# A change to a kernel

A Trainium2 kernel in raw Bass. Each change is traced through the code before it is run; then its result is given, and at the end why.

## The inputs

From the reference program:

~~~python
kernel_name = 'mk_hybrid_d1_jaxref_r4_ea9ce1'
~~~

The reference program's inputs, by name, type and shape:

~~~text
L0_attn_a_x: float32 [4, 1024, 512]
L0_attn_a_in_proj_w: float32 [2192, 512]
L0_attn_a_conv_w: float32 [1152, 4]
L0_attn_a_conv_b: float32 [1152]
L0_attn_a_dt_bias: float32 [16]
L0_attn_a_A_log: float32 [16]
L0_attn_a_D: float32 [16]
L0_attn_a_norm_w: float32 [1024]
L0_attn_a_out_proj_w: float32 [512, 1024]
L0_attn_b_in_proj_w: float32 [512, 2368]
L0_attn_b_conv_w: float32 [1280, 4]
L0_attn_b_conv_b: float32 [1280]
L0_attn_b_A_log: float32 [64]
L0_attn_b_D: float32 [64]
L0_attn_b_dt_bias: float32 [64]
L0_attn_b_norm_w: float32 [1024]
L0_attn_b_out_proj_w: float32 [1024, 512]
L0_ffn_in_gamma: float32 [512]
L0_ffn_in_beta: float32 [512]
L0_ffn_agg_w: float32 [512, 512]
L0_ffn_agg_b: float32 [512]
L0_ffn_pn_gamma: float32 [512]
L0_ffn_pn_beta: float32 [512]
L0_ffn_d1_w: float32 [512, 2048]
L0_ffn_d1_b: float32 [2048]
L0_ffn_d2_w: float32 [2048, 512]
L0_ffn_d2_b: float32 [512]
L0_ffn_bc_w: float32 [512, 512]
L0_ffn_bc_b: float32 [512]
L0_ffn_gate_w: float32 [512, 512]
L0_ffn_gate_b: float32 [512]
L0_ffn_out_gamma: float32 [512]
L0_ffn_out_beta: float32 [512]
~~~

## The kernel

This version passes the check below. Parts that the changes do not touch are left out, as marked.

~~~python
from contextlib import ExitStack
import concourse.bass as bass
from concourse import mybir
F32 = mybir.dt.float32
F32R = mybir.dt.float32r
BF16 = mybir.dt.bfloat16
ALU = mybir.AluOpType
ACT = mybir.ActivationFunctionType
P = 128
DM = 512
KD = DM // P
E = 1024
KE = E // P
BATCH, SEQ = 4, 1024
TOK = BATCH * SEQ
SUP = 256
NSUP = TOK // SUP
SUP_PER_BATCH = SEQ // SUP
TAPS = 4
# ... lines 20 to 26 stand in the diff
def clear_signals(nc, signals):
    for s in signals:
        nc.sync.sem_clear(s)
    nc.all_engine_barrier()
class Steps:
    def __init__(self):
        self.base, self.n = 0, 0
# ... lines 34 to 36 left out
    def section(self, base):
        done = self.base + self.n
        self.base, self.n = base, 0
        return done
class Mixer:
    def __init__(self, tag, heads, head_dim, state, eps, gate_scale, conv_scale, gate_first):
        self.tag, self.H, self.HP, self.N = tag, heads, head_dim, state
# ... lines 44 to 50 stand in the diff
def newton_rsqrt(dve, nc, link, r, v, tmp):
    link(nc.vector.tensor_tensor(tmp, r, r, ALU.mult))
    link(nc.vector.tensor_tensor(tmp, tmp, v, ALU.mult))
    link(nc.vector.tensor_scalar(tmp, tmp, -0.5, 1.5, ALU.mult, ALU.add))
    link(nc.vector.tensor_tensor(r, r, tmp, ALU.mult))
def build_constants(nc, ctx):
    def sb(name, shape, dt=F32):
        return ctx.enter_context(nc.sbuf_tensor(name, shape, dt))
    c = {}
    c["ident"] = sb("ident", [P, P])
    c["tri_le"] = sb("tri_le", [P, P])
# ... lines 62 to 76 stand in the diff
        def _(pool):
            k = [0]
            def step(ins):
                ins.then_inc(made, 1)
# ... lines 81 to 126 stand in the diff
    ctx = ExitStack()
    with ctx:
        def sb(name, shape, dt=F32):
            return ctx.enter_context(nc.sbuf_tensor(f"{cfg.tag}_{name}", shape, dt))
        signals = []
        def sig(name):
            signals.append(ctx.enter_context(nc.semaphore(f"{cfg.tag}_{name}")))
            return signals[-1]
# ... lines 135 to 151 left out
        cv = sb("cv", [P, NB, SUP])
        xs = sb("xs", [P, KE, SUP])
        bcs = sb("bcs", [P, 2, SUP])
        z_raw = sb("z_raw", [P, 2, E])
        zs = sb("zs", [P, 2, E])
# ... lines 157 to 170 stand in the diff
        xw = sb("xw", [P, E])
        state = sb("state", [P, E])
# ... lines 173 to 178 left out
        work, seg, ybank = psum["work"], psum["seg"], psum["y"]
# ... lines 180 to 191 left out
        work_full = sig("work_full")
# ... lines 193 to 200 left out
        silu_done = sig("silu_done")
        zs_done = sig("zs_done")
        xt_ready = sig("xt_ready")
        bt_ready = sig("bt_ready")
        aa_ready = sig("aa_ready")
# ... lines 206 to 212 stand in the diff
        kept = sig("kept")
        y1_ready = sig("y1_ready")
        y1x_ready = sig("y1x_ready")
        xw_ready = sig("xw_ready")
# ... lines 217 to 222 stand in the diff
        yy_done = sig("yy_done")
        yz_done = sig("yz_done")
# ... lines 225 to 229 left out
        pro_uses = (["xnT0", "xnT1", "dt"] + [f"blk{b}" for b in range(NB)] + [f"z{k}" for k in range(4)]
                    + [f"xT{k}" for k in range(4)] + ["BT"])
        tile_end = ["yT{j}a", "yT{j}b", "out{j}"]
        fill0 = ["xnT0", "xnT1", "dt"] + [f"blk{b}" for b in range(NB)]
# ... lines 234 to 240 stand in the diff
            steps += ["small1", "state0a", f"ydiag0.{NS - 1}", "state0b", "yT0a", "yT0b", "out0",
                      "yoff1a", "yoff1b"]
            for s in range(NS):
                steps += [f"seg1.{s}"] + ([f"ydiag1.{s - 1}"] if s else [])
            steps += ["state1a", "state1b", f"ydiag1.{NS - 1}"]
# ... lines 246 to 257 left out
        class Section:
# ... lines 259 to 261 left out
            def full(self, name):
                return self.base + self.uses.index(name) + 1
            def bank(self, name):
                return work[self.uses.index(name) % 2]
# ... lines 266 to 275 left out
        def freed(eng, name, i, n):
            if name[:3] == "xnT":
                eng.wait_ge(xnT_ready, FREE + n * 2 + int(name[3]) + 1)
            elif name == "dt":
                eng.wait_ge(raw_ready, FREE + n + 1)
            elif name[:3] == "blk":
                eng.wait_ge(tap_ready, FREE + n * NB + int(name[3:]) + 1)
            elif name[0] == "z":
                eng.wait_ge(z_ready, FREE + n * 4 + int(name[1]) + 1)
            elif name[:2] == "xT":
# ... lines 286 to 291 stand in the diff
                eng.wait_ge(y1_ready, FREE + i * 4 + 2 * int(name[4]) + "ab".index(name[5]) + 1)
            elif name[:5] == "state":
                eng.wait_ge(state_ready, FREE + i * 4 + 2 * int(name[5]) + "ab".index(name[6]) + 1)
            elif name[:2] == "yT":
                eng.wait_ge(yzT_ready, FREE + i * 4 + 2 * int(name[2]) + "ab".index(name[3]) + 1)
            elif name[:3] == "out":
                eng.wait_ge(out_done, FREE + i * 2 + int(name[3]) + 1)
            else:
                raise ValueError(name)
        with nc.Block() as block:
# ... lines 302 to 322 left out
                def step(i, m):
                    if m is not None:
                        load_x(m)
                    sp.wait_ge(stored, STORED + 16 * i)
                    sp.dma_start(x_res[:], xs_src[i]).then_inc(res_loaded, 16)
                    sp.wait_ge(out_done, FREE + 2 * i + 2)
                    sp.dma_start(xs_dst[i], x_res[:]).then_inc(stored, 16)
# ... lines 330 to 336 left out
            def _(pe):
# ... lines 338 to 342 left out
                def use(name, sec):
# ... lines 344 to 350 left out
                    if name[:3] == "xnT":
                        j = int(name[3])
                        pe.wait_ge(xn_ready, FREE + 2 * n + j + 1)
                        for k in range(KD):
                            mm = nc.tensor.transpose(bank[:, k * P:(k + 1) * P], xn[:, j, k * P:(k + 1) * P], ident[:])
                    elif name == "dt":
                        pe.wait_ge(xnT_ready, FREE + 2 * n + 2)
                        for j in range(2):
                            for k in range(KD):
                                mm = nc.tensor.matmul(bank[:, j * H:(j + 1) * H], xnT[:, k, j * P:(j + 1) * P],
                                                      w_in[:, k, cfg.dt_col:cfg.dt_col + H],
                                                      start=(k == 0), stop=(k == KD - 1))
                    elif name[:3] == "blk":
                        col, m = cfg.blocks[int(name[3:])]
                        mm = project(bank[0:m, 0:SUP], col, m, sec)
                    elif name[0] == "z":
                        j, half = divmod(int(name[1]), 2)
                        for k in range(KD):
                            mm = nc.tensor.matmul(bank[:, :], xnT[:, k, j * P:(j + 1) * P],
                                                  w_in[:, k, half * 512:(half + 1) * 512],
                                                  start=(k == 0), stop=(k == KD - 1))
                    elif name[:2] == "xT":
                        j, half = divmod(int(name[2]), 2)
                        pe.wait_ge(silu_done, FREE + 2 * n + 1)
                        for q in range(4):
                            mm = nc.tensor.transpose(bank[:, q * P:(q + 1) * P],
                                                     xs[:, half * 4 + q, j * P:(j + 1) * P], ident[:])
                    elif name == "BT":
                        pe.wait_ge(silu_done, FREE + 2 * n + 2)
# ... lines 380 to 395 stand in the diff
                        mm = nc.tensor.matmul(bank[:, :], bcs[0:N, 1, j * P:(j + 1) * P],
                                              state[0:N, q * 512:(q + 1) * 512], start=True, stop=True)
                    elif name[:5] == "state":
                        j, q = int(name[5]), "ab".index(name[6])
                        pe.wait_ge(xw_ready, FREE + 2 * i + j + 1)
                        mm = nc.tensor.matmul(bank[0:N, :], bt[:, j, :], xw[:, q * 512:(q + 1) * 512],
                                              start=True, stop=True)
                    elif name[:2] == "yT":
                        j, q = int(name[2]), "ab".index(name[3])
                        pe.wait_ge(yz_done, FREE + 2 * i + j + 1)
                        for b in range(4):
                            mm = nc.tensor.transpose(bank[:, b * P:(b + 1) * P],
                                                     yz[:, (q * 4 + b) * P:(q * 4 + b + 1) * P], ident[:])
                    else:
                        j = int(name[3])
                        pe.wait_ge(yzT_ready, FREE + 2 * (2 * i + j) + 2)
                        for k in range(KE):
                            mm = nc.tensor.matmul(bank[:, :], yzT[:, k, :], w_out[:, k, :],
# ... lines 414 to 431 stand in the diff
                    if s == 0:
                        pe.wait_ge(yy_done, FREE + tile)
                    for h in range(8):
                        head = 8 * s + h
                        mm = nc.tensor.matmul(ybank[:, head * HP:(head + 1) * HP], decay[:, s % 2, h, :],
                                              xdt[:, j, head * HP:(head + 1) * HP], start=True, stop=True)
                    mm.then_inc(ydiag_done, 1)
# ... lines 439 to 460 left out
            def _(act):
                steps = Steps()
                def link(ins):
                    ins.then_inc(a_chain, 1)
                    act.wait_ge(a_chain, steps.next())
# ... lines 466 to 504 left out
                def xt_copy(sec, k):
                    j, half = divmod(k, 2)
                    act.wait_ge(work_full, sec.full(f"xT{k}"))
                    if k == 0:
                        act.wait_ge(y1x_ready, FREE + 2 * sec.n)
                        act.wait_ge(xdt_done, FREE + 2 * sec.n)
                    nc.scalar.copy(xt[:, j, half * 512:(half + 1) * 512], sec.bank(f"xT{k}")[:, :]
                                   ).then_inc(xt_ready, 1)
                def bt_copy(sec):
                    act.wait_ge(work_full, sec.full("BT"))
# ... lines 515 to 532 stand in the diff
                    if cfg.gate_first:
                        act.wait_ge(yz_done, FREE + tile + 1)
# ... lines 535 to 537 left out
                    act.wait_ge(y1x_ready, FREE + tile + 1)
                    nc.scalar.activation(skip[:], src[:], ACT.Square, accum_out=ss[:]).then_inc(sq_done, 1)
                def out_rsqrt(sec, j):
# ... lines 541 to 544 left out
                    nc.scalar.activation(rr[:], rr[:], ACT.Exp, scale=-0.5).then_inc(r1_ready, 1)
                def yzT_copy(sec, j, q):
                    tile = 2 * sec.i + j
                    name = f"yT{j}" + "ab"[q]
                    act.wait_ge(work_full, sec.full(name))
                    act.wait_ge(out_done, FREE + tile)
                    nc.scalar.copy(yzT[:, q * 4:(q + 1) * 4, :],
# ... lines 552 to 558 stand in the diff
                            block_copy(sec, b)
                def tile_finish(sec, j):
# ... lines 561 to 564 left out
                def supertile(sec, with_next):
                    if with_next:
# ... lines 567 to 569 left out
                        fill = spread(list(range(NB)), NS)
                    else:
                        fill = [[]] * NS
# ... lines 573 to 619 left out
            def _(dve):
                steps = Steps()
                def link(ins):
                    ins.then_inc(v_chain, 1)
                    dve.wait_ge(v_chain, steps.next())
# ... lines 625 to 656 left out
                def conv_blocks(sec, pair):
                    dve.wait_ge(tap_ready, FREE + sec.n * NB + pair[-1] + 1)
                    for t in range(HALO):
                        for b in pair:
                            m = cfg.blocks[b][1]
                            ins = nc.vector.scalar_tensor_tensor(
# ... lines 663 to 671 left out
                def halo(sec):
# ... lines 673 to 677 left out
                    nc.vector.tensor_scalar(pre[0:N, KE:NB, 0:HALO], pre[0:N, KE:NB, SUP:SUP + HALO], kn, None,
                                            ALU.mult).then_inc(halo_done, 1)
                def keep_column(sec):
                    n = sec.n
                    dve.wait_ge(kept, FREE + n)
                    k = c["keep"][:, n:n + 1] if isinstance(n, int) else c["keep"][:, bass.ds(n, 1)]
                    nc.vector.tensor_scalar(kcol[:], ones[:, 0:1], k, None, ALU.mult).then_inc(kcol_ready, 1)
# ... lines 685 to 692 stand in the diff
                    dve.wait_ge(ydiag_done, FREE + 2 * n * NS)
                    dve.wait_ge(xw_ready, FREE + 2 * n)
                    for j in range(2):
                        dve.wait_ge(xt_ready, FREE + 4 * n + 2 * j + 2)
                        nc.vector.tensor_tensor(xdt[:, j, :].rearrange("p (h q) -> p h q", h=H),
# ... lines 698 to 725 stand in the diff
                        name = f"yoff{j}" + "ab"[q]
                        dve.wait_ge(work_full, sec.full(name))
# ... lines 728 to 745 stand in the diff
                    dve.wait_ge(dec_done, FREE + tile + 1)
                    for q in range(2):
                        name = f"state{j}" + "ab"[q]
                        dve.wait_ge(work_full, sec.full(name))
                        half = state[0:N, q * 512:(q + 1) * 512]
                        nc.vector.tensor_tensor(half, half, sec.bank(name)[0:N, :], ALU.add
                                                ).then_inc(state_ready, 1)
                def gate(sec, j):
                    tile = 2 * sec.i + j
                    dve.wait_ge(ydiag_done, FREE + NS * (tile + 1))
# ... lines 756 to 767 left out
                def out_add(sec, j):
# ... lines 769 to 773 left out
                    dve.wait_ge(work_full, sec.full(f"out{j}"))
                    nc.vector.scalar_tensor_tensor(out=x_res[:, j, :], in0=sec.bank(f"out{j}")[:, :], scalar=rr[:],
# ... lines 776 to 783 stand in the diff
                        fill = spread(list(range(NB)), NS)
                    else:
                        fill = [[]] * NS
                    from_state(sec, 0)
                    for s in range(NS):
                        slot_mult(sec, 0, s)
                        if fill[s]:
                            conv_blocks(sec, fill[s])
# ... lines 792 to 798 stand in the diff
                    for s in range(NS):
# ... lines 800 to 827 left out
                for k in range(KE):
                    ins = nc.vector.tensor_scalar(w_out[:, k, :], w_out[:, k, :], norm_w[:, k:k + 1], None, ALU.mult)
# ... lines 830 to 842 left out
                norm_stats(1)
# ... lines 844 to 850 stand in the diff
                    assert steps.n == per, (steps.n, per)
                steps.section((NSUP - 2) * per + base)
                supertile(last_but_one(), True)
# ... lines 854 to 880 stand in the diff
                    pool.wait_ge(xt_ready, FREE + 4 * i + 2 * j + 2)
                    pool.wait_ge(sq_done, FREE + tile)
                    nc.gpsimd.tensor_tensor(skip[:].rearrange("p (h q) -> p h q", h=H),
                                            xt[:, j, :].rearrange("p (h q) -> p h q", h=H),
                                            d_skip[:].unsqueeze(2).to_broadcast([P, H, HP]), ALU.mult
                                            ).then_inc(p_chain, 1)
                    pool.wait_ge(y1_ready, FREE + 2 * tile + 2)
                    pool.wait_ge(p_chain, tile + 1)
                    nc.gpsimd.tensor_tensor(y1[:], y1[:], skip[:], ALU.add).then_inc(y1x_ready, 1)
                    pool.wait_ge(xdt_done, FREE + tile + 1)
# ... lines 891 to 904 stand in the diff
                    tile_steps(i, 0, None)
                    tile_steps(i, 1, None)
        clear_signals(nc, signals)
def ffn_phase(nc, tag, c, psum, x_src, x_dst, w):
    K_STEPS, HID = 4, 2048
    KH = HID // P
# ... lines 911 to 918 left out
    with ctx:
        def sb(name, shape, dt=F32):
            return ctx.enter_context(nc.sbuf_tensor(f"{tag}_{name}", shape, dt))
        signals = []
        def sig(name):
            signals.append(ctx.enter_context(nc.semaphore(f"{tag}_{name}")))
            return signals[-1]
# ... lines 926 to 930 left out
        rows = {k: sb(f"{k}_row", [P, DM]) for k in ("gate_b", "bc_b", "out_gamma", "out_beta")}
# ... lines 932 to 947 left out
        seg, ybank, work = psum["seg"], psum["y"], psum["work"]
# ... lines 949 to 1009 left out
                def step(b, m):
                    if m is not None:
                        sp.wait_ge(x1_ready, FREE + NT * m)
                        sp.dma_start(x_in[:], src_t[m]).then_inc(x_loaded, 16)
                    sp.wait_ge(stored, STORED + 16 * b)
                    sp.dma_start(x_res[:], src_t[b]).then_inc(res_loaded, 16)
                    sp.wait_ge(done, FREE + NT * b + NT)
                    sp.dma_start(dst_t[b], x_res[:]).then_inc(stored, 16)
# ... lines 1018 to 1113 left out
                def link(ins):
                    ins.then_inc(a_chain, 1)
                    act.wait_ge(a_chain, steps.next())
# ... lines 1117 to 1150 left out
                def step(b, n, m, par):
                    if n is not None:
                        x1T_copy(n, 0)
                        x1T_copy(n, 1)
                    if m is not None:
                        act.wait_ge(var_ready, m + 1)
                        rsqrt(r_in[:], v_in[:], r0_ready)
                    if n is not None:
                        x1T_copy(n, 2)
                    act.wait_ge(var2_ready, b + 1)
                    rsqrt(r_out[:], v_out[:], r2_ready)
                    if n is not None:
                        x1T_copy(n, 3)
                        for t in range(NT):
                            sigmoid(n, 1 - par, t)
                        nc.scalar.preload_act_table_set(EXP_LN_TABLE)
# ... lines 1167 to 1178 left out
                def link(ins):
                    ins.then_inc(v_chain, 1)
                    dve.wait_ge(v_chain, steps.next())
# ... lines 1182 to 1276 left out
                def step(b, n, m, par):
                    if m is not None:
                        statistics(m)
                    if n is not None:
                        add_gate_bias(n, 1 - par, 0)
                    for t in range(NT):
                        dve.wait_ge(gated, FREE + NT * b + t + 1)
                        ins = nc.vector.tensor_tensor(x1[:, at(par, t), :], x1[:, at(par, t), :],
                                                      gate[:, at(par, t), :], ALU.add)
                        if t == NT - 1:
                            link(ins)
                    for t in range(NT):
                        ins = nc.vector.bn_stats(stats2[:, t, :], x1[:, at(par, t), :])
                    link(ins)
                    nc.vector.memset(carrier[:], 0.0)
                    for t in range(NT):
                        ins = nc.vector.bn_aggr(mv2[:, t, :], stats2[:, t, :])
                    link(ins)
                    nc.vector.tensor_scalar(v_out[:], mv2[:, :, 1], EPS, None, ALU.add
                                            ).then_inc(var2_ready, 1)
                    if n is not None:
                        add_gate_bias(n, 1 - par, 1)
                    dve.wait_ge(r2_ready, b + 1)
                    newton_rsqrt(dve, nc, link, r_out[:], v_out[:], t_in[:])
                    for t in range(NT):
                        nc.vector.tensor_scalar(gate[:, at(par, t), :], x1[:, at(par, t), :], mv2[:, t, 0:1],
                                                r_out[:, t:t + 1], ALU.subtract, ALU.mult).then_inc(normed, 1)
                    if n is not None:
                        add_gate_bias(n, 1 - par, 2)
                    if m is not None:
                        scale_in(m)
                        dve.wait_ge(normed, NT * b + NT)
                        for t in range(NT):
                            make_x1(m, par, t)
                    if n is not None:
                        add_gate_bias(n, 1 - par, 3)
                    for t in range(NT):
                        dve.wait_ge(scaled, NT * b + t + 1)
                        dve.wait_ge(res_beta, NT * b + t + 1)
                        nc.vector.tensor_tensor(x_res[:, t, :], x_res[:, t, :], gate[:, at(par, t), :], ALU.add
                                                ).then_inc(done, 1)
# ... lines 1318 to 1331 left out
                def step(b, par):
                    for t in range(NT):
                        pool.wait_ge(gate_ready, NT * b + t + 1)
                        nc.gpsimd.tensor_tensor(gate[:, at(par, t), :], gate[:, at(par, t), :], msg[:], ALU.mult
                                                ).then_inc(gated, 1)
                    pool.wait_ge(res_loaded, 16 * b + 16)
                    for t in range(NT):
                        nc.gpsimd.tensor_tensor(x_res[:, t, :], x_res[:, t, :], rows["out_beta"][:], ALU.add
                                                ).then_inc(res_beta, 1)
                    for t in range(NT):
                        pool.wait_ge(normed, NT * b + t + 1)
                        nc.gpsimd.tensor_tensor(gate[:, at(par, t), :], gate[:, at(par, t), :], rows["out_gamma"][:],
                                                ALU.mult).then_inc(scaled, 1)
# ... lines 1345 to 1352 left out
def build(nc, out, **a):
# ... lines 1354 to 1362 left out
    with ExitStack() as ctx:
        psum = {
            "work": [ctx.enter_context(nc.psum_tensor(f"work{k}", [P, 512], F32)) for k in range(2)],
            "seg": [ctx.enter_context(nc.psum_tensor(f"seg{k}", [P, 1024], F32)) for k in range(2)],
            "y": ctx.enter_context(nc.psum_tensor("y", [P, 1024], F32)),
# ... lines 1368 to 1398 left out
~~~

## The check

Each version is built for the chip and then run in the instruction-level simulator with its race detector on. The run must end, and the outputs must be finite and agree with the reference within bounds. A version can fail by a data race, a semaphore race, a deadlock, NaN or inf, wrong values, a read of memory that it has not written, or a refusal by the build. The simulator fills memory that was never written with NaN and refuses most reads of bytes that still belong to an earlier tile. The race detector takes semaphore waits and drains, with what follows from them, as order. Queue order serves between TensorE's matmuls and transposes, except in the row-tile case below; on another engine it does not order a compute instruction's write after an earlier compute instruction's read, whatever the distance. It also counts as data races, when nothing orders them, two engines on one PSUM bank and 32-partition quadrant, reads included; two matmuls from different row tiles of one tiling mode into one bank and quadrant; and two Pool instructions in which different Q7 cores both read or both write the same 16 partitions, the cores being counted from each operand's start partition. A wait on an engine's compute instruction covers its earlier compute instructions. Most reads of SBUF or PSUM bytes last written under another tensor's name are refused, padding included.

## Change 1, to the kernel above

~~~diff
--- before.py
+++ after.py
@@ -20,7 +20,6 @@
 HALO = TAPS - 1
 LN_EPS = 1e-5
 FLOOR = -104.0
-MASKED = -30000.0
 FREE = 2
 EXP_LN_TABLE = "natural_log_exp_and_others"
 STORED = 16
@@ -44,7 +43,8 @@
         self.eps, self.gate_scale, self.conv_scale, self.gate_first = eps, gate_scale, conv_scale, gate_first
         self.groups = heads // 4
         self.slots = self.groups // 2
-        self.chunks = max(1, self.groups // 4)
+        self.sets = max(1, heads // 32)
+        self.rows = min(P, 4 * heads)
         self.blocks = [(E + b * P, P) for b in range(KE)] + [(2 * E, state), (2 * E + state, state)]
         self.dt_col = 2 * E + 2 * state
         self.proj = self.dt_col + heads
@@ -62,15 +62,15 @@
     c["tri_gt"] = sb("tri_gt", [P, P])
     c["ones"] = sb("ones", [P, P])
     c["mean_w"] = sb("mean_w", [P, P])
-    c["ident_bf"] = sb("ident_bf", [P, P], BF16)
-    c["masked_bf"] = sb("masked_bf", [P, 4, P], BF16)
-    c["in_group"] = sb("in_group", [P, 16])
-    c["in_head"] = sb("in_head", [P, 4])
+    c["of_head"] = sb("of_head", [P, 8])
+    c["low_row"], c["sign_row"] = sb("low_row", [P, 1]), sb("sign_row", [P, 1])
+    c["l_row"], c["s_row"] = sb("l_row", [P, 1]), sb("s_row", [P, 1])
     c["keep"] = sb("keep", [P, NSUP + 1])
-    c["lhs"] = [sb("lhs_hi", [P, 16, P], F32R), sb("lhs_lo", [P, 16, P], F32R)]
-    c["rhs"] = [sb("rhs_hi", [P, 4, P], F32R), sb("rhs_lo", [P, 4, P], F32R)]
-    grp = sb("grp", [P, 2, 16])
-    hd = sb("hd", [P, 4, 32])
+    c["lhs"] = sb("lhs", [P, 2, P], F32R)
+    c["rhs"] = [sb("rhs0", [P, 8, P], F32R), sb("rhs1", [P, 8, P], F32R)]
+    hd = sb("hd", [P, 8, 16])
+    low = sb("low", [P, 8, 8])
+    lrow = sb("lrow", [P, 16, 4])
     made, built = (ctx.enter_context(nc.semaphore(n)) for n in ("const_made", "const_built"))
     with nc.Block() as block:
         @block.gpsimd
@@ -81,46 +81,42 @@
                 k[0] += 1
                 pool.wait_ge(made, k[0])
             for t, v in (("ident", 0.0), ("tri_le", 1.0), ("tri_gt", 1.0), ("ones", 1.0), ("mean_w", 1.0 / DM),
-                         ("ident_bf", 0.0), ("masked_bf", 0.0), ("keep", 1.0)):
+                         ("keep", 1.0)):
                 step(nc.gpsimd.memset(c[t][:], v))
-            step(nc.gpsimd.memset(grp[:], 1.0))
-            step(nc.gpsimd.memset(hd[:], 0.0))
+            for t in (hd, low, lrow):
+                step(nc.gpsimd.memset(t[:], 0.0))
             step(nc.gpsimd.affine_select(out=c["ident"][:], in_=c["ident"][:], compare_op=ALU.not_equal, fill=1.0,
                                          base=0, pattern=[[-1, P]], channel_multiplier=1))
-            step(nc.gpsimd.affine_select(out=c["ident_bf"][:], in_=c["ident_bf"][:], compare_op=ALU.not_equal,
-                                         fill=1.0, base=0, pattern=[[-1, P]], channel_multiplier=1))
             step(nc.gpsimd.affine_select(out=c["tri_le"][:], in_=c["tri_le"][:], compare_op=ALU.is_ge, fill=0.0,
                                          base=0, pattern=[[1, P]], channel_multiplier=-1))
             step(nc.gpsimd.affine_select(out=c["tri_gt"][:], in_=c["tri_gt"][:], compare_op=ALU.is_gt, fill=0.0,
                                          base=0, pattern=[[-1, P]], channel_multiplier=1))
-            step(nc.gpsimd.affine_select(out=c["masked_bf"][:], in_=c["masked_bf"][:], compare_op=ALU.is_ge,
-                                         fill=MASKED, base=0, pattern=[[0, 4], [1, P]], channel_multiplier=-1))
-            step(nc.gpsimd.affine_select(out=grp[:], in_=grp[:], compare_op=ALU.is_ge, fill=0.0,
-                                         base=0, pattern=[[-64, 2], [-4, 16]], channel_multiplier=1))
-            step(nc.gpsimd.affine_select(out=grp[:], in_=grp[:], compare_op=ALU.is_ge, fill=0.0,
-                                         base=3, pattern=[[64, 2], [4, 16]], channel_multiplier=-1))
             step(nc.gpsimd.affine_select(out=hd[:], in_=hd[:], compare_op=ALU.not_equal, fill=1.0,
-                                         base=0, pattern=[[-1, 4], [-4, 32]], channel_multiplier=1))
+                                         base=0, pattern=[[-1, 8], [-8, 16]], channel_multiplier=1))
+            step(nc.gpsimd.affine_select(out=low[:], in_=low[:], compare_op=ALU.not_equal, fill=1.0,
+                                         base=-8, pattern=[[-1, 8], [-16, 8]], channel_multiplier=1))
+            step(nc.gpsimd.affine_select(out=lrow[:], in_=lrow[:], compare_op=ALU.not_equal, fill=1.0,
+                                         base=0, pattern=[[-1, 16], [-32, 4]], channel_multiplier=1))
             for b in range(BATCH):
                 step(nc.gpsimd.memset(c["keep"][:, b * SUP_PER_BATCH:b * SUP_PER_BATCH + 1], 0.0))
             c["steps"] = k[0]
         @block.vector
         def _(dve):
             dve.wait_ge(made, c["steps"])
-            nc.vector.tensor_tensor(c["in_group"][:], grp[:, 0], grp[:, 1], ALU.add).then_inc(built, 1)
-            nc.vector.tensor_reduce(c["in_head"][:], hd[:], mybir.AxisListType.X, ALU.add).then_inc(built, 1)
-            dve.wait_ge(built, 2)
-            for part in range(2):
-                nc.vector.tensor_copy(c["lhs"][part][0:64], c["in_group"][0:64].unsqueeze(2).to_broadcast([64, 16, P])
-                                      ).then_inc(built, 1)
-                nc.vector.tensor_copy(c["rhs"][part][64:P], c["in_head"][64:P].unsqueeze(2).to_broadcast([64, 4, P])
-                                      ).then_inc(built, 1)
-            dve.wait_ge(built, 6)
+            nc.vector.tensor_reduce(c["of_head"][:], hd[:], mybir.AxisListType.X, ALU.add).then_inc(built, 1)
+            nc.vector.tensor_reduce(c["low_row"][:], low[:].rearrange("p a b -> p (a b)"), mybir.AxisListType.X, ALU.add
+                                    ).then_inc(built, 1)
+            nc.vector.tensor_reduce(c["l_row"][:], lrow[:].rearrange("p a b -> p (a b)"), mybir.AxisListType.X, ALU.add
+                                    ).then_inc(built, 1)
+            dve.wait_ge(built, 3)
+            nc.vector.tensor_scalar(c["sign_row"][:], c["low_row"][:], -2.0, 1.0, ALU.mult, ALU.add).then_inc(built, 1)
+            nc.vector.tensor_scalar(c["s_row"][:], c["l_row"][:], -1.0, 1.0, ALU.mult, ALU.add).then_inc(built, 1)
+            dve.wait_ge(built, 5)
     return c
 def mixer_phase(nc, cfg, c, mem, psum, x_src, x_dst, w):
-    H, HP, N, NS, G = cfg.H, cfg.HP, cfg.N, cfg.slots, cfg.groups
+    H, HP, N, NS = cfg.H, cfg.HP, cfg.N, cfg.slots
     NB = len(cfg.blocks)
-    CHG = G // cfg.chunks
+    NSET, R = cfg.sets, cfg.rows
     ident, tri_le, tri_gt, ones = c["ident"], c["tri_le"], c["tri_gt"], c["ones"]
     xs_src = x_src.rearrange("(s j p) d -> s p j d", p=P, j=2)
     xs_dst = x_dst.rearrange("(s j p) d -> s p j d", p=P, j=2)
@@ -157,14 +153,15 @@
         raw, sp_e = sb("raw", [P, 2, H]), sb("sp_e", [P, 2, H])
         dt = sb("dt", [P, 2, H])
         a_step = sb("a_step", [P, 2, H])
-        aa = sb("aa", [P, 2, P])
+        aa = sb("aa", [P, 2, NS, 4, 8])
         xt = sb("xt", [P, 2, E])
         bt = sb("bt", [P, 2, N])
         xdt = sb("xdt", [P, 2, E])
-        cs3 = sb("cs3", [P, 3, H])
-        e3 = sb("e3", [P, 3, H])
-        gt = sb("gt", [P, P])
-        hi, lo = sb("hi", [P, P], F32R), sb("lo", [P, P], F32R)
+        cs3 = sb("cs3", [P, 3, 2, H])
+        e3 = sb("e3", [P, 3, 2, H])
+        gt = sb("gt", [P, 2, P])
+        hi = sb("hi", [P, NSET, P], F32R)
+        parts, l_side = sb("parts", [P, NSET, P]), sb("l_side", [P, NSET, P])
         decay = sb("decay", [P, 2, 8, P])
         y1 = sb("y1", [P, E])
         skip = sb("skip", [P, E])
@@ -206,7 +203,9 @@
         xdt_done = sig("xdt_done")
         cs3_ready = sig("cs3_ready")
         hilo_ready = sig("hilo_ready")
-        rhs_ready = sig("rhs_ready")
+        gt_ready = sig("gt_ready")
+        l_side_ready = sig("l_side_ready")
+        rhs_ready = [sig("rhs0_ready"), sig("rhs1_ready")]
         lhs_ready = sig("lhs_ready")
         e3_ready = sig("e3_ready")
         kcol_ready = sig("kcol_ready")
@@ -217,6 +216,7 @@
         dec_done = sig("dec_done")
         state_ready = sig("state_ready")
         seg_full = sig("seg_full")
+        relu_done = sig("relu_done")
         exp_done = sig("exp_done")
         m_ready = sig("m_ready")
         ydiag_done = sig("ydiag_done")
@@ -234,7 +234,7 @@
         def spread(names, slots):
             return [names[len(names) * s // slots:len(names) * (s + 1) // slots] for s in range(slots)]
         def schedule(with_next):
-            steps = ["small0"] + (["xnT0", "xnT1", "dt"] if with_next else []) + ["yoff0a", "yoff0b"]
+            steps = ["sums", "GT", "small0"] + (["xnT0", "xnT1", "dt"] if with_next else []) + ["yoff0a", "yoff0b"]
             fill = spread(fill0[3:], NS) if with_next else [[]] * NS
             for s in range(NS):
                 steps += [f"seg0.{s}"] + fill[s] + ([f"ydiag0.{s - 1}"] if s else [])
@@ -286,6 +286,10 @@
                 eng.wait_ge(xt_ready, FREE + n * 4 + int(name[2]) + 1)
             elif name == "BT":
                 eng.wait_ge(bt_ready, FREE + n + 1)
+            elif name == "sums":
+                eng.wait_ge(cs3_ready, i + 1)
+            elif name == "GT":
+                eng.wait_ge(gt_ready, i + 1)
             elif name[:5] == "small":
                 eng.wait_ge(hilo_ready, FREE + i * 2 + int(name[5]) + 1)
             elif name[:4] == "yoff":
@@ -380,16 +384,24 @@
                         for j in range(2):
                             mm = nc.tensor.matmul(bank[:, j * N:(j + 1) * N], bcs[0:N, 0, j * P:(j + 1) * P],
                                                   ident[0:N, 0:N], start=True, stop=True)
+                    elif name == "sums":
+                        pe.wait_ge(aa_ready, i + 1)
+                        for k, tri in enumerate((tri_le, tri_gt, ones)):
+                            mm = nc.tensor.matmul(bank[:, k * 2 * H:(k + 1) * 2 * H], tri[:],
+                                                  aa[:, :, :, 0, :].rearrange("p j g e -> p (j g) e"),
+                                                  start=True, stop=True)
+                    elif name == "GT":
+                        pe.wait_ge(silu_done, FREE + 2 * i + 2)
+                        for j in range(2):
+                            mm = nc.tensor.matmul(bank[:, j * P:(j + 1) * P], bcs[0:N, 0, j * P:(j + 1) * P],
+                                                  bcs[0:N, 1, j * P:(j + 1) * P], start=True, stop=True)
                     elif name[:5] == "small":
                         j = int(name[5])
                         pe.wait_ge(aa_ready, i + 1)
-                        pe.wait_ge(silu_done, FREE + 2 * i + 2)
-                        nc.tensor.matmul(bank[:, 0:H], tri_le[:], aa[:, j, 0:H], start=True, stop=True)
-                        nc.tensor.matmul(bank[:, H:2 * H], tri_gt[:], aa[:, j, 0:H], start=True, stop=True)
-                        nc.tensor.matmul(bank[:, 2 * H:3 * H], ones[:], aa[:, j, 0:H], start=True, stop=True)
-                        nc.tensor.matmul(bank[:, 192:320], aa[:, j, :], tri_le[:], start=True, stop=True)
-                        mm = nc.tensor.matmul(bank[:, 320:448], bcs[0:N, 0, j * P:(j + 1) * P],
-                                              bcs[0:N, 1, j * P:(j + 1) * P], start=True, stop=True)
+                        for k in range(NSET):
+                            mm = nc.tensor.matmul(bank[0:R, k * P:(k + 1) * P],
+                                                  aa[:, j, 4 * k:min(NS, 4 * k + 4)].rearrange("p g a e -> p (g a e)"),
+                                                  tri_le[:], start=True, stop=True)
                     elif name[:4] == "yoff":
                         j, q = int(name[4]), "ab".index(name[5])
                         pe.wait_ge(state_ready, FREE + 2 * (2 * i + j))
@@ -414,18 +426,14 @@
                                                   start=(k == 0), stop=(k == KE - 1))
                     mm.then_inc(work_full, 1)
                 def seg_slot(tile, s):
-                    pe.wait_ge(lhs_ready, FREE + tile * cfg.chunks + (2 * s + 1) // CHG + 1)
-                    pe.wait_ge(rhs_ready, tile + 1)
+                    pe.wait_ge(lhs_ready, tile + 1)
+                    pe.wait_ge(rhs_ready[s // 4], tile + 1)
                     pe.wait_ge(exp_done, FREE + tile * NS + s - 1)
+                    rows = slice(32 * (s % 4), 32 * (s % 4) + 32)
                     for q in range(2):
-                        g = 2 * s + q
-                        dst = seg[s % 2][:, q * 512:(q + 1) * 512]
-                        for part in range(2):
-                            nc.tensor.matmul(dst, c["lhs"][part][:, g, :],
-                                             c["rhs"][part][:].rearrange("p h l -> p (h l)"),
-                                             start=(part == 0), stop=False)
-                        mm = nc.tensor.matmul(dst, c["ident_bf"][:], c["masked_bf"][:].rearrange("p h l -> p (h l)"),
-                                              start=False, stop=True)
+                        mm = nc.tensor.matmul(seg[s % 2][:, q * 512:(q + 1) * 512], c["lhs"][rows, s // 4, :],
+                                              c["rhs"][s // 4][rows, 4 * q:4 * q + 4, :].rearrange("p h l -> p (h l)"),
+                                              start=True, stop=True)
                     mm.then_inc(seg_full, 1)
                 def ydiag_slot(tile, j, s):
                     pe.wait_ge(m_ready, FREE + tile * NS + s + 1)
@@ -515,18 +523,20 @@
                     act.wait_ge(state_ready, FREE + 4 * sec.n)
                     nc.scalar.copy(bt[:].rearrange("p j n -> p (j n)"), sec.bank("BT")[:, 0:2 * N]
                                    ).then_inc(bt_ready, 1)
-                def sums_exp(sec, j):
-                    tile = 2 * sec.i + j
-                    act.wait_ge(cs3_ready, tile + 1)
-                    act.wait_ge(dec_done, FREE + tile)
-                    act.wait_ge(y1_ready, FREE + 2 * tile)
+                def sums_exp(sec):
+                    act.wait_ge(cs3_ready, sec.i + 1)
+                    act.wait_ge(dec_done, FREE + 2 * sec.i)
+                    act.wait_ge(y1_ready, FREE + 4 * sec.i)
                     nc.scalar.activation(e3[:], cs3[:], ACT.Exp).then_inc(e3_ready, 1)
                 def slot_exp(sec, j, s):
                     u = (2 * sec.i + j) * NS + s
                     act.wait_ge(seg_full, u + 1)
                     act.wait_ge(ydiag_done, FREE + u - 1)
-                    nc.scalar.activation(decay[:, s % 2].rearrange("p h l -> p (h l)"), seg[s % 2][:, :], ACT.Exp
-                                         ).then_inc(exp_done, 1)
+                    nc.scalar.activation(seg[s % 2][:, :], seg[s % 2][:, :], ACT.Relu, scale=-1.0
+                                         ).then_inc(relu_done, 1)
+                    act.wait_ge(relu_done, u + 1)
+                    nc.scalar.activation(decay[:, s % 2].rearrange("p h l -> p (h l)"), seg[s % 2][:, :], ACT.Exp,
+                                         scale=-1.0).then_inc(exp_done, 1)
                 def square(sec, j):
                     tile = 2 * sec.i + j
                     src = yz if cfg.gate_first else yy
@@ -552,7 +562,8 @@
                                    sec.bank(name)[:, :].rearrange("p (k t) -> p k t", k=4)
                                    ).then_inc(yzT_ready, 1)
                 def tile_steps(sec, j, fill):
-                    sums_exp(sec, j)
+                    if j == 0:
+                        sums_exp(sec)
                     for s in range(NS):
                         slot_exp(sec, j, s)
                         for b in fill[s]:
@@ -685,8 +696,11 @@
                 def next_decays(sec):
                     n = sec.n
                     dve.wait_ge(hilo_ready, FREE + 2 * n)
-                    nc.vector.tensor_scalar(aa[:, :, 0:H], a_step[:], FLOOR, None, ALU.max)
-                    nc.vector.tensor_scalar(aa[:, :, 64:64 + H], a_step[:], FLOOR, -1.0, ALU.max, ALU.mult
+                    steps4 = a_step[:].rearrange("p j (g e) -> p (j g) e", e=8).unsqueeze(2).to_broadcast(
+                        [P, 2 * NS, 2, 8])
+                    rows4 = aa[:].rearrange("p j g a e -> p (j g) a e")
+                    nc.vector.tensor_scalar(rows4[:, :, 0:2, :], steps4, FLOOR, None, ALU.max)
+                    nc.vector.tensor_scalar(rows4[:, :, 2:4, :], steps4, FLOOR, -1.0, ALU.max, ALU.mult
                                             ).then_inc(aa_ready, 1)
                 def next_xdt(sec):
                     n = sec.n
@@ -698,28 +712,36 @@
                                                 xt[:, j, :].rearrange("p (h q) -> p h q", h=H),
                                                 dt[:, j, :].unsqueeze(2).to_broadcast([P, H, HP]), ALU.mult
                                                 ).then_inc(xdt_done, 1)
+                def sums(sec):
+                    dve.wait_ge(work_full, sec.full("sums"))
+                    dve.wait_ge(e3_ready, FREE + sec.i)
+                    nc.vector.tensor_copy(cs3[:].rearrange("p a j h -> p (a j h)"), sec.bank("sums")[:, 0:6 * H]
+                                          ).then_inc(cs3_ready, 1)
+                def masked_gt(sec):
+                    dve.wait_ge(work_full, sec.full("GT"))
+                    dve.wait_ge(m_ready, FREE + 2 * sec.i * NS)
+                    nc.vector.tensor_tensor(gt[:], sec.bank("GT")[:, 0:2 * P].rearrange("p (j l) -> p j l", j=2),
+                                            tri_le[:].unsqueeze(1).to_broadcast([P, 2, P]), ALU.mult
+                                            ).then_inc(gt_ready, 1)
                 def small(sec, j):
                     tile = 2 * sec.i + j
-                    bank = sec.bank(f"small{j}")
                     dve.wait_ge(work_full, sec.full(f"small{j}"))
-                    dve.wait_ge(e3_ready, FREE + tile)
-                    nc.vector.tensor_copy(cs3[:].rearrange("p a h -> p (a h)"), bank[:, 0:3 * H]
-                                          ).then_inc(cs3_ready, 1)
-                    dve.wait_ge(m_ready, FREE + tile * NS)
-                    link(nc.vector.tensor_copy(gt[:], bank[:, 320:448]))
-                    dve.wait_ge(lhs_ready, FREE + tile * cfg.chunks)
-                    link(nc.vector.tensor_copy(hi[:], bank[:, 192:320]))
-                    nc.vector.tensor_tensor(lo[:], bank[:, 192:320], hi[:].bitcast(F32), ALU.subtract
-                                            ).then_inc(hilo_ready, 1)
-                def small_rhs(sec, j):
-                    tile = 2 * sec.i + j
+                    sums_of = sec.bank(f"small{j}")[0:R, 0:NSET * P]
+                    flat = [t[0:R].rearrange("p k l -> p (k l)") for t in (hi, parts, l_side)]
+                    link(nc.vector.tensor_scalar(flat[0], sums_of, c["sign_row"][0:R], None, ALU.mult))
+                    nc.vector.scalar_tensor_tensor(out=flat[1], in0=sums_of, scalar=c["low_row"][0:R],
+                                                   in1=flat[0].bitcast(F32), op0=ALU.mult, op1=ALU.add
+                                                   ).then_inc(hilo_ready, 1)
                     dve.wait_ge(hilo_ready, FREE + tile + 1)
                     dve.wait_ge(exp_done, FREE + tile * NS)
-                    for part, src in enumerate((hi, lo)):
-                        ins = nc.vector.tensor_tensor(
-                            c["rhs"][part][0:64], src[0:64].bitcast(F32).unsqueeze(1).to_broadcast([64, 4, P]),
-                            c["in_head"][0:64].unsqueeze(2).to_broadcast([64, 4, P]), ALU.mult)
-                    ins.then_inc(rhs_ready, 1)
+                    nc.vector.tensor_scalar(flat[2], flat[1], c["l_row"][0:R], c["s_row"][0:R], ALU.mult, ALU.add
+                                            ).then_inc(l_side_ready, 1)
+                    nc.vector.tensor_scalar(c["lhs"][0:R, 0:NSET, :].rearrange("p k l -> p (k l)"), flat[1],
+                                            c["s_row"][0:R], c["l_row"][0:R], ALU.mult, ALU.add).then_inc(lhs_ready, 1)
+                    dve.wait_ge(l_side_ready, tile + 1)
+                    nc.vector.tensor_tensor(c["rhs"][0][0:R], l_side[0:R, 0].unsqueeze(1).to_broadcast([R, 8, P]),
+                                            c["of_head"][0:R].unsqueeze(2).to_broadcast([R, 8, P]), ALU.mult
+                                            ).then_inc(rhs_ready[0], 1)
                 def from_state(sec, j):
                     tile = 2 * sec.i + j
                     for q in range(2):
@@ -728,18 +750,20 @@
                         if q == 0:
                             if j == 0:
                                 dve.wait_ge(kept, FREE + sec.i + 1)
-                            dve.wait_ge(e3_ready, FREE + tile + 1)
+                            dve.wait_ge(e3_ready, FREE + sec.i + 1)
                             dve.wait_ge(yy_done, FREE + tile)
                         hh = H // 2
                         nc.vector.tensor_tensor(y1[:, q * 512:(q + 1) * 512].rearrange("p (h q) -> p h q", h=hh),
                                                 sec.bank(name)[:, :].rearrange("p (h q) -> p h q", h=hh),
-                                                e3[:, 0, q * hh:(q + 1) * hh].unsqueeze(2).to_broadcast([P, hh, HP]),
+                                                e3[:, 0, j, q * hh:(q + 1) * hh].unsqueeze(2).to_broadcast([P, hh, HP]),
                                                 ALU.mult).then_inc(y1_ready, 1)
                 def slot_mult(sec, j, s):
                     u = (2 * sec.i + j) * NS + s
                     dve.wait_ge(exp_done, FREE + u + 1)
+                    if s == 0:
+                        dve.wait_ge(gt_ready, sec.i + 1)
                     nc.vector.tensor_tensor(decay[:, s % 2], decay[:, s % 2],
-                                            gt[:].unsqueeze(1).to_broadcast([P, 8, P]), ALU.mult
+                                            gt[:, j].unsqueeze(1).to_broadcast([P, 8, P]), ALU.mult
                                             ).then_inc(m_ready, 1)
                 def state_add(sec, j):
                     tile = 2 * sec.i + j
@@ -776,8 +800,9 @@
                                                    in1=x_res[:, j, :], op0=ALU.mult, op1=ALU.add
                                                    ).then_inc(out_done, 1)
                 def supertile(sec, with_next):
+                    sums(sec)
+                    masked_gt(sec)
                     small(sec, 0)
-                    small_rhs(sec, 0)
                     if with_next:
                         dt_raw(sec)
                         dt_finish(sec)
@@ -792,7 +817,6 @@
                     small(sec, 1)
                     state_add(sec, 0)
                     gate(sec, 0)
-                    small_rhs(sec, 1)
                     rms_var(sec, 0)
                     out_add(sec, 0)
                     from_state(sec, 1)
@@ -844,7 +868,7 @@
                 norm_apply(1)
                 next_xdt(sec)
                 base = steps.section(0)
-                per = 2 + 4 + 4 + 2 * 2 + 2 * NB + 2 * 4
+                per = 2 + 4 + 4 + 2 + 2 * NB + 2 * 4
                 with dve.Fori(0, NSUP - 2) as i:
                     steps.section(i * per + base)
                     supertile(body(i), True)
@@ -854,27 +878,19 @@
                 supertile(last(), False)
             @block.gpsimd
             def _(pool):
-                def operands(i, j):
-                    tile = 2 * i + j
-                    pool.wait_ge(hilo_ready, FREE + tile + 1)
-                    pool.wait_ge(exp_done, FREE + tile * NS)
-                    pool.wait_ge(dec_done, FREE + tile)
-                    for ch in range(cfg.chunks):
-                        for part, src in enumerate((hi, lo)):
-                            g = slice(ch * CHG, (ch + 1) * CHG)
-                            ins = nc.gpsimd.tensor_tensor(
-                                c["lhs"][part][64:P, g, :],
-                                src[64:P].bitcast(F32).unsqueeze(1).to_broadcast([64, CHG, P]),
-                                c["in_group"][64:P, g].unsqueeze(2).to_broadcast([64, CHG, P]), ALU.mult)
-                        ins.then_inc(lhs_ready, 1)
+                def second_rhs(tile):
+                    pool.wait_ge(l_side_ready, tile + 1)
+                    nc.gpsimd.tensor_tensor(c["rhs"][1][:], l_side[:, 1].unsqueeze(1).to_broadcast([P, 8, P]),
+                                            c["of_head"][:].unsqueeze(2).to_broadcast([P, 8, P]), ALU.mult
+                                            ).then_inc(rhs_ready[1], 1)
                 def tile_steps(i, j, k):
                     tile = 2 * i + j
-                    operands(i, j)
-                    pool.wait_ge(lhs_ready, FREE + (tile + 1) * cfg.chunks)
-                    pool.wait_ge(e3_ready, FREE + tile + 1)
+                    if NSET == 2:
+                        second_rhs(tile)
+                    pool.wait_ge(e3_ready, FREE + i + 1)
                     if j == 0:
                         pool.wait_ge(kcol_ready, i + 1)
-                        nc.gpsimd.tensor_tensor(e3[:, 0:3:2, :], e3[:, 0:3:2, :],
+                        nc.gpsimd.tensor_tensor(e3[:, 0:3:2, 0, :], e3[:, 0:3:2, 0, :],
                                                 kcol[:].unsqueeze(2).to_broadcast([P, 2, H]), ALU.mult
                                                 ).then_inc(kept, 1)
                         pool.wait_ge(kept, FREE + i + 1)
@@ -891,14 +907,14 @@
                     pool.wait_ge(state_ready, FREE + 2 * tile)
                     nc.gpsimd.tensor_tensor(xw[:].rearrange("p (h q) -> p h q", h=H),
                                             xdt[:, j, :].rearrange("p (h q) -> p h q", h=H),
-                                            e3[:, 1, :].unsqueeze(2).to_broadcast([P, H, HP]), ALU.mult
+                                            e3[:, 1, j, :].unsqueeze(2).to_broadcast([P, H, HP]), ALU.mult
                                             ).then_inc(xw_ready, 1)
                     pool.wait_ge(xw_ready, FREE + tile + 1)
                     nc.gpsimd.tensor_tensor(state[0:N].rearrange("p (h q) -> p h q", h=H),
                                             state[0:N].rearrange("p (h q) -> p h q", h=H),
-                                            e3[0:N, 2, :].unsqueeze(2).to_broadcast([N, H, HP]), ALU.mult
+                                            e3[0:N, 2, j, :].unsqueeze(2).to_broadcast([N, H, HP]), ALU.mult
                                             ).then_inc(dec_done, 1)
-                for s in (lhs_ready, y1x_ready, dec_done, kept, xw_ready):
+                for s in (y1x_ready, dec_done, kept, xw_ready):
                     pool.sem_inc(s, FREE)
                 pool.wait_ge(weights, cfg.weight_count)
                 with pool.Fori(0, NSUP) as i:
~~~

### Trace

1. The diff in order.
 - `MASKED` is dropped; `chunks` becomes `sets`, `rows`.
 - Constants: `of_head`, `low_row`, `sign_row`, `l_row`, `s_row`, a smaller `lhs`, `rhs[0..1]`.
 - `aa` becomes [P,2,NS,4,8]; `cs3` and `e3` gain a j axis; `gt` holds both tiles; `parts` and `l_side` are new.
 - Semaphores `gt_ready`, `l_side_ready`, two `rhs_ready`, `relu_done`.
 - Work uses "sums" and "GT", with `freed` clauses.
 - `seg_slot` becomes one K=32 matmul per bank.
 - ACT: one `sums_exp` per supertile, Relu before Exp.
 - DVE: `next_decays`, `sums`, `masked_gt`, `small`, `from_state`, `slot_mult`, `per`.
 - Pool: `operands` goes, `second_rhs` comes.

2. Constants. `low` is 1 where p = 8 + a + 16b, so `low_row` marks rows with p%16 >= 8. `sign_row` is -1 there and 1 elsewhere. `l_row` marks p%32 < 16, and `s_row` is its complement. `of_head[p,h]` is 1 where p%8 = h. Three DVE reductions are waited at `built` 3, the two dependent ones at 5. All Pool writes are covered by `made`. SBUF shrinks: the old lhs alone took 16 KiB per partition, the new lhs and rhs take 9 KiB.

3. Is the algebra right? Row p = 32g + 8a + e. `aa` has a=0,1 equal to the floored step and a=2,3 its negative. `small` gives S, S, -S, -S. With `sign_row`, hi is hi(S), -hi(S), -hi(S), hi(S). `parts = sums*low + hi` gives hi, S-hi, -hi, -(S-hi). `l_side` keeps rows a=0,1 and puts 1 in a=2,3; `lhs` does the reverse. The product over 32 rows, masked to e=h, is S_l - S_s. Above the diagonal it is positive; Relu with scale -1 then Exp with scale -1 yields exp(min(x,0)), at most 1, and `gt` is zero there through `tri_le`. Values are finite and right.

4. Shapes. NS = H/8. With H=64: NS=8, NSET=2, R=128, `small` uses 256 columns, `sums` 6*64 = 384. With H=16: NS=2, R=64, one set, lhsT has 2*32 = 64 columns. All fit 512 columns. `aa[:, :, :, 0, :]` has j stride 32*NS and g stride 32, so (j g) merges. The columns arrive as (j, h), which is the `cs3` layout. `a_step` has j stride H = 8*NS and merges as well. The rhs of `sums` is three-dimensional against a flat output with the same 2H elements; no printed line rejects it.

5. Row tiles in the seg banks. Slot 0 uses rows 0:32, slot 2 rows 64:96, both into `seg[0]`. Could they race? `seg_slot` waits `exp_done` at FREE+u-1, which is Exp of u-2 done, and that followed `seg_full` of u-2. The two matmuls are thus ordered by semaphores, not by queue. The Trainium skill's tensor engine page admits row starts 0/32/64/96, so slot 3 at partition 96 is a legal start.

6. Relu. It rewrites PSUM in fp32, allowed for ScalarE. Exp reads it after `relu_done` u+1, with u counting 0, 1, ... one per slot. PE rewrites the bank only after that Exp. "Cheap functions in every set", as the Trainium skill's ScalarE page says, covers relu beside exp and ln.

7. Work banks. Two uses were added, so the `% 2` parity over a section is kept. "small0" reuses the bank of "sums" after `cs3_ready` i+1; the next use reuses GT's bank after `gt_ready` i+1. DVE runs sums, masked_gt, small0 in PE's order. `sums` waits `e3_ready` FREE+i, the Exp of the preceding supertile, so nothing is circular. The `small` bank is released by `hilo_ready`, on the second of its two readers.

8. `aa` reuse. `next_decays(n)` waits `hilo_ready` FREE+2n, hence small1 of n-1 and the earlier sums matmuls have finished. `aa_ready` sits on the second writer and covers the first.

9. `e3` and `cs3`. ACT waits `dec_done` FREE+2i, covering Pool's readers of both previous tiles, and `y1_ready` FREE+4i, covering DVE's four. i=0: FREE and FREE; i=7: FREE+14 and FREE+28; i=15: FREE+30 and FREE+60. DVE's tile 1 `from_state` has no `kept` wait of its own; Pool's in-place keep touches only index 0 of the j axis, so tile 1's columns are disjoint. Pool itself waits `kept` before its later reads.

10. `small`'s scratch. `hi` is rewritten for the next tile; its last reader was waited through `hilo_ready`. `parts` is read by the `lhs` writer without a direct wait. Is the rewrite by the next `small` loose? Between them DVE waits `exp_done` in `slot_mult`, which needs `seg_full`, which needs `lhs_ready` tile+1. Ordered. `l_side` is rewritten after `exp_done` FREE+tile*NS: the previous tile's slot 7 needed `rhs_ready[1]`, so Pool's read is done, and slot 0 needed `rhs_ready[0]`. The same wait protects `lhs` and `rhs[0]` against PE.

11. Pool `second_rhs`. It waits `l_side_ready` tile+1, whose producer waited for all Exps of the previous tile, so PE has left `rhs[1]`. It runs only with R=128, so every row is written. Every Pool operand now starts at partition 0, keeping cores on their own partitions.

12. Waits lost with `operands`: `hilo_ready`, `exp_done`, `dec_done`, `lhs_ready`. Does the `skip` write now float over Pool's earlier read of it? `sq_done` FREE+tile follows square(tile-1), which waited `y1x_ready` FREE+tile. Closed. `xw` writes, and `state` writes against the previous tile, are held by `state_ready` FREE+2*tile, where DVE's add followed PE and `dec_done`; against this tile's yoff matmuls the `state` write is held by `y1_ready`. `y1` is held by `y1_ready`.

13. `gt`. The write waits `m_ready` FREE+2*i*NS, all multiplies of the previous supertile; `slot_mult` waits `gt_ready` i+1 for both tiles. GT reads `bcs` after silu; yoff1 comes later on PE, and a wait on it covers GT. The silu writer's own waits are left out.

14. Counts. `lhs_ready` lost its FREE at Pool and its consumer now waits tile+1. `small` has one link instead of two, so 2*2 becomes 2 in `per`. `masked_gt` and `sums` have no links. The assertion holds.

15. Forecast: no failure is found. The riskiest new access is the alternation of row tiles in one seg bank; it is closed by `pe.wait_ge(exp_done, FREE + tile * NS + s - 1)`. What remains is builder acceptance of the reshaped operands.

Verdict before the run: it passes the check (chance of passing: 85 in 100).

### Result

The version passed the check. It also gave the right result on a Trainium2 chip.

## Why change 1 passed

A near version produced NaN or inf:

~~~text
NonfiniteError: dt.float32@seg0_set:[[1024, 128], [1, 1024]]_acted has 65024 nonfinite elements, 49.609375%
~~~

From that version to this one:

~~~diff
--- before.py
+++ after.py
@@ -21,5 +21,4 @@
 LN_EPS = 1e-5
 FLOOR = -104.0
-LARGE = 3.0e38
 FREE = 2
 EXP_LN_TABLE = "natural_log_exp_and_others"
@@ -218,4 +217,5 @@
         state_ready = sig("state_ready")
         seg_full = sig("seg_full")
+        relu_done = sig("relu_done")
         exp_done = sig("exp_done")
         m_ready = sig("m_ready")
@@ -533,6 +533,9 @@
                     act.wait_ge(seg_full, u + 1)
                     act.wait_ge(ydiag_done, FREE + u - 1)
-                    nc.scalar.activation(decay[:, s % 2].rearrange("p h l -> p (h l)"), seg[s % 2][:, :], ACT.Exp
-                                         ).then_inc(exp_done, 1)
+                    nc.scalar.activation(seg[s % 2][:, :], seg[s % 2][:, :], ACT.Relu, scale=-1.0
+                                         ).then_inc(relu_done, 1)
+                    act.wait_ge(relu_done, u + 1)
+                    nc.scalar.activation(decay[:, s % 2].rearrange("p h l -> p (h l)"), seg[s % 2][:, :], ACT.Exp,
+                                         scale=-1.0).then_inc(exp_done, 1)
                 def square(sec, j):
                     tile = 2 * sec.i + j
@@ -760,7 +763,7 @@
                     if s == 0:
                         dve.wait_ge(gt_ready, sec.i + 1)
-                    nc.vector.scalar_tensor_tensor(out=decay[:, s % 2], in0=decay[:, s % 2], scalar=LARGE,
-                                                   in1=gt[:, j].unsqueeze(1).to_broadcast([P, 8, P]),
-                                                   op0=ALU.min, op1=ALU.mult).then_inc(m_ready, 1)
+                    nc.vector.tensor_tensor(decay[:, s % 2], decay[:, s % 2],
+                                            gt[:, j].unsqueeze(1).to_broadcast([P, 8, P]), ALU.mult
+                                            ).then_inc(m_ready, 1)
                 def state_add(sec, j):
                     tile = 2 * sec.i + j
~~~

The change drops the mask matmul that added `MASKED` above the diagonal, so the seg banks now hold positive differences S_l - S_s there. That is where it could most easily have broken: Exp of a large positive value overflows to inf. Multiplying by a `gt` that is zero there comes too late.

The protecting lines are `nc.scalar.activation(seg[s % 2][:, :], seg[s % 2][:, :], ACT.Relu, scale=-1.0)`, the wait on `relu_done`, and the Exp with `scale=-1.0`. Together they compute exp(min(x, 0)), at most 1.

The near version applied Exp directly and clamped afterwards with `op0=ALU.min` against `LARGE`. A finite output could follow, but the check refuses inf on the way. Its message names the activated view of `seg0` with 65024 nonfinite elements. A strict triangle of 128 by 128 has 8128 entries, and eight heads give 65024, or 49.609375% of 131072. The count fits every entry above the diagonal, which is likely the set hit; the message does not list positions.

The deciding rule, no nonfinite value in an activation's result even midway, comes from the check and the message. The row-tile alternation in a seg bank is ordered separately by `pe.wait_ge(exp_done, FREE + tile * NS + s - 1)`.

The trace in hindsight. The forecast was right. Step 3 decided it: it found the positive values above the diagonal and followed Relu and Exp to a bound of 1. Step 6 ordered the two activations through `relu_done`. Step 15 ranked the row tiles as riskiest, while step 3 had already closed the hazard that the near version met. The result settles the doubt about builder acceptance of the reshaped operands in steps 4 and 15. Step 13 left the silu writer's waits on `bcs` open, as those lines are left out. The chip result is reported as right.

To carry over. When a change removes an additive mask before an exponential and relies on a later zero multiply, check the sign and size of the masked entries and that the clamp stands before the exponential, since a clamp on its output leaves inf on the way.
